# A change to a kernel

A Trainium2 kernel in raw Bass. Each change is traced through the code before it is run; then its result is given, and at the end why.

## The inputs

From the reference program:

~~~python
kernel_name = 'mk_hybrid_d1_jaxref_r4_5c62de'
~~~

The reference program's inputs, by name, type and shape:

~~~text
L0_attn_a_x: float32 [4, 512, 512]
L0_attn_a_gamma: float32 [512]
L0_attn_a_beta: float32 [512]
L0_attn_a_W1: float32 [128, 512]
L0_attn_a_b1: float32 [128]
L0_attn_a_W2: float32 [64, 128]
L0_attn_a_b2: float32 [64]
L0_attn_a_W3: float32 [1, 64]
L0_attn_a_b3: float32 [1]
L0_attn_a_Wqkv: float32 [192, 512]
L0_attn_a_bqkv: float32 [192]
L0_attn_a_Wout: float32 [512, 64]
L0_attn_a_bout: float32 [512]
L0_attn_b_W_attn: float32 [512, 1536]
L0_attn_b_W_proj: float32 [512, 512]
L0_attn_b_lambda_q1: float32 [512]
L0_attn_b_lambda_k1: float32 [512]
L0_attn_b_lambda_q2: float32 [512]
L0_attn_b_lambda_k2: float32 [512]
L0_ffn_w_gate_up: float32 [4096, 512]
L0_ffn_w_down: float32 [512, 2048]
~~~

## The kernel

This version passes the check below. Parts that the changes do not touch are left out, as marked.

~~~python
from collections import Counter
from contextlib import ExitStack
import concourse.bass as bass
from concourse import mybir
ALU = mybir.AluOpType
ACT = mybir.ActivationFunctionType
AX = mybir.AxisListType
F32 = mybir.dt.float32
F32R = mybir.dt.float32r
BF16 = mybir.dt.bfloat16
F16 = mybir.dt.float16
P = 128
B, S, D = 4, 512, 512
NT = S // P
ND = D // P
F1, F2 = 128, 64
TOPK = max(1, int(S * 0.1))
HA, KA = 32, 64
# ... lines 19 to 23 left out
MASKED = -1e30
TAKEN = -3e38
SENTINEL = 3e38
KEPT_ABOVE = -2.9e38
PAD = (-TOPK) % 8
HALVES = 6
STACK = 16 * (HALVES + 1)
# ... lines 31 to 33 left out
    def wait_ge(self, sem, value):
        if value > self.seen.get(sem.name, 0):
            self.engine.wait_ge(sem, value)
            self.seen[sem.name] = value
class Chain:
    def __init__(self, queue, sem):
        self.queue, self.sem, self.count = queue, sem, 0
# ... lines 41 to 46 left out
    for step in order:
# ... lines 48 to 52 left out
def build(nc, d):
    with ExitStack() as ctx:
# ... lines 55 to 61 left out
        def sb(mem, name, shape, dt=F32):
            return mem.enter_context(nc.sbuf_tensor(name, shape, dt))
        k.flag, k.sb = signal, sb
        k.ps = ctx.enter_context(nc.psum_tensor("ps", [P, 8, 512], F32))
# ... lines 66 to 70 left out
        k.x_var, k.x_sd, k.x_r0, k.x_t, k.x_rs = (sb(ctx, "x_" + part, [P, B * NT])
                                                  for part in ("var", "sd", "r0", "t", "rs"))
        k.root_unused = sb(ctx, "root_unused", [P, 1])
        k.dve_chain = Chain(k.dve, signal("dve_chain"))
        k.pool_setup = signal("pool_setup")
        k.ffn_flags, k.ffn_before = {}, {}
        attn_a_mem = ctx.enter_context(ExitStack())
        a = attention_a_memory(k, attn_a_mem)
        pair_mem = ctx.enter_context(ExitStack())
        p = pair_memory(k, pair_mem)
        pair_order = order_of_pairs()
        pair_stage = pairs(k, p, a)
        for step in pair_order:
            for program in pair_stage:
                program(*step)
        pair_mem.close()
# ... lines 87 to 92 stand in the diff
            queue.wait_ge(p.qk_split, B)
            queue.wait_ge(p.v_made, B)
        heads_mem = ctx.enter_context(ExitStack())
        order = order_of_attention_a()
        k.nth = numbered(order)
        heads_stage = attention_a(k, p, a, heads_mem, k.nth)
# ... lines 99 to 105 stand in the diff
        ffn_mem = ctx.enter_context(ExitStack())
        x_added, ffn_stage = feed_forward(k, "ffn1", None, ffn_mem, Freed(a), a.var_made, a.sd_made)
        for step in order[n:] + later_units():
            for program in heads_stage if step[0] in OF_HEADS else ffn_stage:
                program(*step)
        ffn_mem.close()
        load_root(k)
        for queue in queues:
            queue.wait_ge(x_added, NT * UNITS_F)
        x_added = attention_b(k)
        load_root(k)
        for queue in queues:
            queue.wait_ge(x_added, B * NT)
        stored = signal("stored")
        ffn_mem = ctx.enter_context(ExitStack())
        x_added, ffn_stage = feed_forward(k, "ffn2", stored, ffn_mem, AllFree(), signal("ffn2_var_made"),
                                          signal("ffn2_sd_made"))
        for step in first_unit() + later_units():
            for program in ffn_stage:
                program(*step)
        k.sp.wait_ge(stored, 16 * B)
def load_root(k):
    k.act.wait_ge(k.pool_setup, IDENT_READY)
# ... lines 129 to 145 left out
CHUNK = 16
CHUNKS = B * HA // CHUNK
LEAD, KEYS_AHEAD = 36, 1
# ... lines 149 to 151 left out
FIRST_LATER = {0: ("x_low",), 1: ("x_high", "qk"), 3: ("values",), 5: ("qk_low",), 7: ("values_out",)}
NEXT = {8: ("stats_low",), 9: ("stats_high",), 10: ("first_var",), 13: ("first_root",), 14: ("y_low",), 15: ("y_high",),
# ... lines 154 to 157 left out
        48: ("lower_halves",), 49: ("qk",), 52: ("qk_low",), 53: ("values",), 57: ("values_out",)}
N_PAIR, NG = 20, 6
def order_of_pairs():
    order = [step for part in FIRST for step in (("project", 0, part), ("split_w2",))[:1 + (part == "turn1")]]
    order.append(("act_row", 0, 1))
    rounds, behind = [], []
    for tile in range(B * NT):
        b = tile // NT
        for r in range(16):
            at = tile % NT * 16 + r
            order.append(("pair", tile, r))
            if r % 2 and (tile, r) != (B * NT - 1, 15):
                order.append(("act_row", tile + (r + 2) // 16, (r + 2) % 16))
            if r % 2:
                for step in behind:
                    order.append(("layer2", *step))
                    if step[1] == 15:
                        order.append(("sim", step[0]))
                        rounds += [("top", step[0], i) for i in range(8)]
                behind = []
            behind.append((tile, r))
            if r % 2 and rounds and (r > 1 or rounds[0][1] < tile - 1):
                order.append(rounds.pop(0))
            if b == 0:
                order += [("project", 0, part) for part in FIRST_LATER.get(at, ())]
# ... lines 183 to 192 stand in the diff
            order.append(("scores", c, h, pair))
            if pair == 0 and CHUNK * c + h + KEYS_AHEAD < CHUNKS * CHUNK:
                order.append(("own_keys", CHUNK * c + h + KEYS_AHEAD))
            if (h, pair) == (CHUNK - 1, 1):
                places.append(("place", c))
    def place():
        while places and ("scores", places[0][1], CHUNK - 1, 1) not in order[-3:]:
            order.append(places.pop(0))
# ... lines 201 to 206 stand in the diff
            side += [("turn", b + 1, t) for t in range(NT)]
        for i in range(2 * CHUNK):
            keys, h = divmod(i, CHUNK)
            if h % 2 == 0:
                next_maxima()
            order += [("exp", c, keys, h, 0), ("exp", c, keys, h, 1)]
            place()
            if h % 2:
                next_maxima()
            if weighted and h % 2 == 0:
                order.append(weighted.pop(0))
                if order[-1][1:] == (c - 1, 1, CHUNK // 4 - 1, 1) and c % 2 == 0:
                    side[:0] = finish_steps(b - 1)
            if h % 4 == 3:
# ... lines 221 to 226 stand in the diff
                order.append(("early_root",))
    beside = iter(FIRST_ROWS)
    for h in range(CHUNK):
        for keys in range(2):
            order.append(("last_exp", h, keys))
            if weighted:
                order.append(weighted.pop(0))
        order += next(beside, [])
        if h % 4 == 3:
            weighted += [("weighted", CHUNKS - 1, keys, h // 4, j) for keys in range(2) for j in range(2)]
    assert next(beside, None) is None
    order += [("operand", 0, 1), ("operand", 0, 2)] + weighted + side + [("product", 0, 11)]
    for among, steps in FIRST_UNIT:
        order += [(kind, B - 1, t) for kind, t in among] + steps
    return order + first_tail()
OF_HEADS = ("own_keys", "values", "turn", "scores", "place", "exp", "last_exp", "weighted", "divide", "feature",
            "project_a", "early_root")
def finish_steps(b):
    steps = []
    for t in range(NT + 2):
        if t < NT:
            steps.append(("divide", b, t))
        if 1 <= t <= NT:
            steps.append(("feature", b, t - 1))
        if t >= 2:
            steps.append(("project_a", b, t - 2))
    return steps
def attention_a_memory(k, mem):
    a = Core()
    sb, signal = k.sb, k.flag
    a.ks = sb(mem, "ks", [STACK, B, 2, S])
# ... lines 258 to 266 stand in the diff
    a.own_step_made = signal("own_step_made")
    a.x_added = signal("x_added_a")
    a.own_keys_made, a.v_aug_made, a.mask_turned, a.scores_done, a.exp_in, a.ex_made, a.weighted_done = (
        signal(n) for n in ("own_keys_made", "v_aug_made", "mask_turned", "scores_done", "exp_in", "ex_made",
                            "weighted_done"))
    a.var_made, a.sd_made = signal("ffn1_var_made"), signal("ffn1_sd_made")
    return a
class AllFree:
    def rows(self, queue):
        return
    exp_banks = keys = last_banks = exponentials = all = rows
class Freed:
    def __init__(self, a):
        self.a = a
    def rows(self, queue):
        queue.wait_ge(self.a.own_keys_made, CHUNKS * CHUNK)
# ... lines 283 to 298 left out
def pair_memory(k, mem):
    p = Core()
    sb, signal = k.sb, k.flag
    p.key_words = sb(mem, "key_words", [F1, 2, S])
    p.row_words = sb(mem, "row_words", [F1, 2, S])
    p.key_part = sb(mem, "key_part", [F1, 2, S])
    p.row_part = sb(mem, "row_part", [F1, 2, S])
    p.row_bias = sb(mem, "row_bias", [P, 2, S // 2])
    p.w2_t = sb(mem, "w2_t", [F1, F2])
    p.w2_scaled = sb(mem, "w2_scaled", [F1, F2])
    p.w2_minus = sb(mem, "w2_minus", [F1, F2])
    p.w2_hi = sb(mem, "w2_hi", [F1, F2], F16)
    p.w2_lo = sb(mem, "w2_lo", [F1, F2], F16)
    p.b2_twice = sb(mem, "b2_twice", [P, 1])
    p.ones_row = sb(mem, "ones_row", [1, P])
    p.largest = sb(mem, "largest", [F1, 2])
    p.largest_one = sb(mem, "largest_one", [1, 1])
    p.w_scale = sb(mem, "w_scale", [P, 2])
    p.h_scale = sb(mem, "h_scale", [P, B, 2])
# ... lines 318 to 323 stand in the diff
    p.xn_t = sb(mem, "xn_t", [P, ND, S])
    p.gamma = sb(mem, "gamma", [P, ND])
    p.beta = sb(mem, "beta", [P, ND])
    p.w1_t = sb(mem, "w1_t", [P, ND, F1])
    p.b1 = sb(mem, "b1", [F1, 1])
    p.wqkv_t = sb(mem, "wqkv_t", [P, ND, 3 * KA])
    p.b_qk = sb(mem, "b_qk", [P, 1])
    p.b_v = sb(mem, "b_v", [P, KA])
    p.qk_hi = sb(mem, "qk_hi", [P, S], F32R)
    p.qk_lo = sb(mem, "qk_lo", [P, S], F32R)
    p.ln_stats = sb(mem, "ln_stats", [P, NT, 6])
    p.ln_mv = sb(mem, "ln_mv", [P, NT, 2])
    p.ln_var, p.ln_sd, p.ln_r0, p.ln_root, p.ln_t = (sb(mem, "ln_" + part, [P, NT])
                                                     for part in ("var", "sd", "r0", "root", "t"))
    p.x_scale, p.x_shift = (sb(mem, part, [P, NT]) for part in ("x_scale", "x_shift"))
    p.pair_in = sb(mem, "pair_in", [F1, N_PAIR, S])
# ... lines 340 to 343 left out
    p.small, p.small_all = signal("small_pair"), 16 * 5
# ... lines 345 to 360 left out
IDENT_READY, W3_ZERO, ONES_ROW, STACKS_EDGED = 3, 4, 5, 7
# ... lines 362 to 364 left out
def pairs(k, p, a):
    nc, d, ps, x = k.nc, k.d, k.ps, k.x
    pe, dve, act, pool, sp, chain = k.pe, k.dve, k.act, k.pool, k.sp, k.dve_chain
# ... lines 368 to 395 left out
    def scale_of_largest(n, bank, scale):
        dve.wait_ge(p.largest_spread, n + 1)
        chain(nc.vector.tensor_scalar(scale[:, 0:1], ps[:, bank, P:P + 1], LEAST, 1.0 / TOP, ALU.max, ALU.mult))
        chain(nc.vector.reciprocal(scale[:, 0:1], scale[:, 0:1]))
        chain(nc.vector.tensor_scalar(scale[:, 1:2], scale[:, 0:1], -1.0, None, ALU.mult))
    def halves(words):
        return words.bitcast(F16).rearrange("p (s two) -> p s two", two=2)
    for t in range(NT):
        queue = nc.scalar if t % 2 else nc.sync
        queue.dma_start(x[:, t, :], x_dram[0][:, t, :]).then_inc(p.x_in[0][t // 2], 16)
    nc.scalar.dma_start(p.w2_t[:, :], d["w2_t"]).then_inc(p.first_weights, 16)
    nc.scalar.dma_start(p.b1[:, :], d["b1"]).then_inc(p.first_weights, 16)
    for out, name in ((p.gamma, "gamma"), (p.beta, "beta"), (p.w1_t, "w1_t"), (p.wqkv_t, "wqkv_t"), (p.b_qk, "b_qk")):
        nc.sync.dma_start(out[:], d[name]).then_inc(p.weights, 16)
    nc.sync.dma_start(p.b_v[:, :], d["b_v"].partition_broadcast(P)).then_inc(p.weights, 16)
    for half in range(2):
        nc.sync.dma_start(p.b2_twice[F2 * half:F2 * half + F2, :], d["b2"]).then_inc(p.small, 16)
    nc.sync.dma_start(p.b3_all[:, :], d["b3"].partition_broadcast(P)).then_inc(p.small, 16)
    sp.wait_ge(k.pool_setup, W3_ZERO)
    for half in range(2):
        nc.sync.dma_start(p.w3_slide[F2 * half:F2 * half + F2, 30 + half:31 + half], d["w3_t"]).then_inc(p.small, 16)
    for b in range(1, B):
# ... lines 418 to 424 stand in the diff
    pool.wait_ge(k.pool_setup, 1)
    nc.gpsimd.affine_select(out=k.ident[:, :], in_=k.ident[:, :], compare_op=ALU.not_equal, fill=1.0, base=0,
                            pattern=[[-1, P]], channel_multiplier=1).then_inc(k.pool_setup, 1)
    pool.wait_ge(k.pool_setup, 2)
    nc.gpsimd.tensor_copy(k.ident_bf[:, :], k.ident[:, :]).then_inc(k.pool_setup, 1)
    nc.gpsimd.memset(p.w3_slide[:, :], 0.0).then_inc(k.pool_setup, 1)
    pool.wait_ge(k.pool_setup, 4)
    nc.gpsimd.memset(p.ones_row[:, :], 1.0).then_inc(k.pool_setup, 1)
    pool.wait_ge(k.pool_setup, 5)
# ... lines 434 to 439 stand in the diff
            turn_largest(0, 0)
            spread_largest(0, 0)
        elif kind == "project":
            b, part = at
            uses = SIDE_USES * b
            if part in TURNS:
                f = TURNS.index(part)
                pe.wait_ge(p.z_made, b + 1)
                pe.wait_ge(k.pool_setup, IDENT_READY)
                side_free(pe, uses + f)
                for t in range(NT):
                    s = nc.tensor.transpose(ps[:, side(uses + f), t * P:t * P + P], p.z[:, t, f * P:f * P + P],
                                            k.ident[:, :])
                s.then_inc(p.z_turned, 1)
            elif part == "features":
# ... lines 455 to 473 left out
            elif part == "qk":
                side_free(pe, uses + 6)
                for f in range(ND):
                    s = nc.tensor.matmul(ps[:, side(uses + 6), :], p.wqkv_t[:, f, 0:2 * KA], p.xn_t[:, f, :],
                                         start=f == 0, stop=f == ND - 1)
                s.then_inc(p.qk_done, 1)
            elif part == "values":
                side_free(pe, uses + 7)
                for t in range(NT):
                    for f in range(ND):
                        s = nc.tensor.matmul(ps[:, side(uses + 7), t * KA:t * KA + KA], p.xn_t[:, f, t * P:t * P + P],
                                             p.wqkv_t[:, f, 2 * KA:3 * KA], start=f == 0, stop=f == ND - 1)
                s.then_inc(p.v_done, 1)
        elif kind == "pair":
            tile, r = at
            pe.wait_ge(p.small, p.small_all)
# ... lines 490 to 527 left out
    def vector(kind, *at):
        if kind == "split_w2":
# ... lines 530 to 534 left out
            chain(nc.vector.tensor_scalar(p.w2_scaled[:, :], p.w2_t[:, :], p.w_scale[:, 0:1], None, ALU.mult))
            chain(nc.vector.tensor_scalar(p.w2_minus[:, :], p.w2_t[:, :], p.w_scale[:, 1:2], None, ALU.mult))
            chain(nc.vector.tensor_copy(p.w2_hi[:, :], p.w2_minus[:, :]))
            nc.vector.tensor_tensor(p.w2_lo[:, :], p.w2_minus[:, :], p.w2_hi[:, :],
                                    ALU.subtract).then_inc(p.w2_split, 1)
            dve.wait_ge(p.w2_split, 1)
        elif kind == "project":
            b, part = at
            uses = SIDE_USES * b
            if part in ("stats_low", "stats_high", "y_stats_low", "y_stats_high"):
# ... lines 545 to 552 left out
                chain(nc.vector.bn_stats(p.ln_stats[:, 2 * half + 1, :], src(2 * half + 1)))
                nc.vector.bn_aggr(p.ln_mv[:, 2 * half, :], p.ln_stats[:, 2 * half, :])
                chain(nc.vector.bn_aggr(p.ln_mv[:, 2 * half + 1, :], p.ln_stats[:, 2 * half + 1, :]))
# ... lines 556 to 566 left out
            elif part in ("y_low", "y_high", "z_low", "z_high"):
# ... lines 568 to 570 left out
                for t in range(2 * half, 2 * half + 2):
                    s = nc.vector.tensor_scalar(p.z[:, t, :], src[:, t, :], p.ln_mv[:, t, 0:1], p.ln_root[:, t:t + 1],
                                                ALU.subtract, ALU.mult)
                if half or made is p.y_made:
                    s.then_inc(made, 1)
            elif part == "largest":
# ... lines 577 to 579 left out
                chain(nc.vector.tensor_reduce(p.largest[:, 1:2], p.row_part[:, b % 2, :], AX.X, ALU.max,
# ... lines 581 to 585 left out
            elif part == "scale":
                scale_of_largest(b + 1, side(uses + 5), p.h_scale[:, b, :])
                dve.wait_ge(p.small, p.small_all)
                chain(nc.vector.tensor_tensor(p.out_scale[:, b, 0:1], p.h_scale[:, b, 0:1], p.w_scale[:, 0:1], ALU.mult))
# ... lines 590 to 592 left out
            elif part == "lower_halves":
                dve.wait_ge(p.upper_made, 2 * b + 2)
                for words, of in ((p.row_words, p.row_part), (p.key_words, p.key_part)):
                    s = nc.vector.tensor_tensor(halves(words[:, b % 2, :])[:, :, 0], of[:, b % 2, :],
                                                halves(words[:, b % 2, :])[:, :, 1], ALU.subtract)
                s.then_inc(p.words_made, 1)
            elif part == "qk_low":
# ... lines 600 to 603 left out
                nc.vector.scalar_tensor_tensor(p.qk_lo[:, :], ps[:, side(uses + 6), :], p.b_qk[:, 0:1],
                                               p.qk_hi[:, :].bitcast(F32), ALU.add,
                                               ALU.subtract).then_inc(p.qk_split, 1)
            elif part == "values_out":
                dve.wait_ge(p.v_done, b + 1)
                dve.wait_ge(p.weights, p.weights_all)
                for t in range(NT):
                    s = nc.vector.tensor_tensor(a.v_a[:, b, t, :, :].rearrange("p h e -> p (h e)"),
                                                ps[:, side(uses + 7), t * KA:t * KA + KA], p.b_v[:, :], ALU.add)
                s.then_inc(p.v_made, 1)
        elif kind == "pair":
            tile, r = at
            b = tile // NT
            dve.wait_ge(p.words_made, b + 1)
            for g in range(2):
                n = 32 * tile + 2 * r + g
                for i in range(2 if r % 2 and g else 4):
                    dve.wait_ge(p.pair_out, 2 * (n - N_PAIR // 4) + i // 2 + 1)
                    row = tile % NT * P + 32 * (2 * g + i // 2) + 2 * r + i % 2
                    s = nc.vector.tensor_scalar(p.pair_in[:, (4 * n + i) % N_PAIR, :],
                                                p.key_words[:, b % 2, :], p.row_words[:, b % 2, row:row + 1], None,
                                                ALU.min)
# ... lines 626 to 638 stand in the diff
            b, part = at
            uses = SIDE_USES * b
            if part in ("first_var", "second_var"):
                n = 2 * b + (part == "second_var") + 1
                act.wait_ge(p.ln_var_made, n)
                nc.scalar.activation(p.ln_sd[:, :], p.ln_var[:, :], ACT.Sqrt).then_inc(p.ln_sd_made, 1)
            elif part in ("x_low", "x_high"):
                half = part == "x_high"
                act.wait_ge(p.x_shift_made, b + 1)
                act.wait_ge(p.y_made, 2 * b + half + 1)
                for t in range(2 * half, 2 * half + 2):
                    s = nc.scalar.activation(x[:, NT * b + t, :], x[:, NT * b + t, :], ACT.Identity,
                                             bias=p.x_shift[:, t:t + 1], scale=p.x_scale[:, t:t + 1])
                s.then_inc(p.x_plus_y, 1)
            elif part in TURNS:
                f = TURNS.index(part)
# ... lines 655 to 657 left out
                nc.scalar.activation(p.xn_t[:, f, :], ps[:, side(uses + f), :], ACT.Identity, bias=p.beta[:, f:f + 1],
                                     scale=p.gamma[:, f:f + 1]).then_inc(p.xn_made, 1)
            elif part == "row_sum":
# ... lines 661 to 664 left out
                nc.scalar.activation(p.row_part[:, b % 2, :], ps[:, side(uses + 4), :], ACT.Identity,
                                     bias=p.b1[:, 0:1]).then_inc(p.row_sum_made, 1)
# ... lines 667 to 678 left out
            elif part == "row_bias":
# ... lines 680 to 682 left out
                nc.scalar.activation(p.row_bias[:, b % 2, :], ps[:, side(uses + 5), 0:S // 2], ACT.Identity,
                                     bias=p.out_scale[:, b, 2:3],
                                     scale=p.w_scale[:, 0:1]).then_inc(p.row_bias_made, 1)
            elif part == "qk":
# ... lines 687 to 690 left out
                nc.scalar.activation(p.qk_hi[:, :], ps[:, side(uses + 6), :], ACT.Identity,
                                     bias=p.b_qk[:, 0:1]).then_inc(p.qk_hi_made, 1)
        elif kind == "pair":
            tile, r = at
            act.wait_ge(p.small, p.small_all)
            for g in range(2):
# ... lines 697 to 700 left out
                for which in range(2):
                    act.wait_ge(p.pair_out, 2 * n + which + 1)
                    rows = (tile % NT * P + 32 * (2 * g + which) + 2 * r) // 2
                    bias = p.row_bias[:, tile // NT % 2, rows:rows + 1]
                    if r % 2 and g and which:
                        bias = p.out_scale[:, tile // NT, 2:3]
                    nc.scalar.activation(p.pair_mid[:, n % NG, which, :], ps[:, bank + which, :], ACT.Relu,
                                         bias=bias).then_inc(p.mid_made, 1)
        elif kind == "act_row":
            tile, r = at
            b, n = tile // NT, 32 * tile + 2 * r + 1
            act.wait_ge(p.parts_made, b + 1)
            act.wait_ge(p.pair_out, 2 * (n + 1 - N_PAIR // 4))
            for half in range(2):
                row = tile % NT * P + 32 * 3 + 2 * r + half
                s = nc.scalar.activation(p.pair_in[:, (4 * n + 2 + half) % N_PAIR, :], p.key_part[:, b % 2, :],
                                         ACT.Relu, bias=p.row_part[:, b % 2, row:row + 1], scale=-1.0)
            s.then_inc(p.act_row_made, 1)
        elif kind == "sim":
            tile, = at
# ... lines 721 to 737 stand in the diff
        if kind == "project" and at[1] == "qk_low":
            b = at[0]
            sp.wait_ge(p.qk_split, b + 1)
            for u in range(2):
                for t, (q_src, k_src) in enumerate(((p.qk_hi, p.qk_hi), (p.qk_lo, p.qk_hi), (p.qk_hi, p.qk_lo))):
                    for dst, src, first in ((a.qs, q_src, 0), (a.ks, k_src, KA)):
                        at_u = first + 32 * u
                        nc.sync.dma_start(dst[32 * t:32 * t + 32, b, u, :].bitcast(F32),
                                          src[at_u:at_u + 32, :].bitcast(F32)).then_inc(p.stacked[b % 2], 16)
    return tensor, vector, scalar, gpsimd, sync
def attention_a(k, p, a, mem, nth):
    nc, ps, x = k.nc, k.ps, k.x
    pe, dve, act, pool, sp, chain = k.pe, k.dve, k.act, k.pool, k.sp, k.dve_chain
    sb, signal = k.sb, k.flag
    N_EX, N_KEYS = 16, 28
    EXP_BANKS, OUT_BANK, SIDE_BANK = (4, 5), 6, 7
    GROUPS = CHUNK // 4
    first_keys = sb(mem, "first_keys", [STACK, CHUNK, S], F32R)
# ... lines 756 to 758 left out
    v_aug = sb(mem, "v_aug", [P, 2, NT, HA, 3 * GROUPS])
# ... lines 760 to 763 left out
    ao_feat = sb(mem, "ao_feat", [KA + 1, 2, P])
    key_mem = mem.enter_context(ExitStack())
    more_keys = sb(key_mem, "more_keys", [STACK, N_KEYS - CHUNK, S], F32R)
    key_rooms = []
    own_keys_made, v_aug_made, mask_turned = a.own_keys_made, a.v_aug_made, a.mask_turned
    scores_done, exp_in, ex_made, weighted_done = a.scores_done, a.exp_in, a.ex_made, a.weighted_done
    edges_made, mask_t_made, maxes_made, maxes_turned, max_t_made, ao_t_made = (
        signal(n) for n in ("edges_made", "mask_t_made", "maxes_made", "maxes_turned", "max_t_made", "ao_t_made"))
    sums_turned, ao_made, ao_turned, feat_made, out_done = (
        signal(n) for n in ("sums_turned", "ao_made", "ao_turned", "feat_made", "out_done"))
    bank_zero = signal("bank_zero")
    in_place = [signal("maxima_even"), signal("maxima_odd")]
    side_bank, side_before, users, last = {}, {}, 0, {}
    for step in nth:
        if step[0] not in ("turn", "place", "divide", "feature", "project_a"):
            continue
        bank = SIDE_BANK
        if step[0] in ("divide", "feature", "project_a") and step[1] == B - 1:
            bank, users = (SIDE_BANK, EXP_BANKS[1])[users % 2], users + 1
        side_bank[step], side_before[step] = bank, last.get(bank)
        last[bank] = step
    def side_free(step):
        before = side_before[step]
        if before is None:
            if side_bank[step] != SIDE_BANK:
                pe.wait_ge(ex_made, LAST_EXP)
                pe.wait_ge(k.ffn_flags["turned_by_dve"], 4)
        elif before[0] == "turn":
            pe.wait_ge(mask_t_made, nth[before])
        elif before[0] == "place":
            pe.wait_ge(max_t_made, nth[before])
        elif before[0] == "divide":
            pe.wait_ge(ao_made, nth[before])
        elif before[0] == "feature":
# ... lines 798 to 816 stand in the diff
    LAST_EXP, ROOMS = 4 * CHUNK * (CHUNKS - 1), N_EX + N_KEYS - CHUNK
    def nth_exp(c, keys, h, j):
        return 2 * (CHUNK * (2 * c + keys) + h) + j
    def own_keys(n):
        i = n % N_KEYS
        return first_keys[:, i, :] if i < CHUNK else more_keys[:, i - CHUNK, :]
    def nth_pair(h, keys):
        return LAST_EXP + 2 * h + keys
    def room(h, keys):
        i = (4 * h + 2 * keys + N_EX) % ROOMS
        return key_rooms[0][:, i - N_EX:i - N_EX + 2, :] if i >= N_EX else ex[:, i:i + 2, :]
    def values_of(c, keys, h, j):
        if c == CHUNKS - 1:
            return room(h, keys)[:, j, :]
        return ex[:, nth_exp(c, keys, h, j) % N_EX, :]
    def room_free(h, keys):
# ... lines 833 to 838 left out
    def tensor(kind, *at):
        step = (kind, *at)
        if kind == "turn":
# ... lines 842 to 844 left out
            pe.wait_ge(a.mask_made, NT * b + NT)
            for i in range(NT):
                s = nc.tensor.transpose(bank[:, i * P:i * P + P], a.mask[:, NT * b + i, t * P:t * P + P],
                                        k.ident_bf[:, :])
            s.then_inc(mask_turned, 1)
        elif kind == "scores":
# ... lines 851 to 854 left out
            if h == 0:
                pe.wait_ge(a.mask_made, NT * b + NT)
                for t in range(2 * pair, 2 * pair + 2):
                    nc.tensor.matmul(ps[:, t, :], k.ident_bf[:, :], a.mask[:, NT * b + t, :], start=True, stop=True)
            for t in range(2 * pair, 2 * pair + 2):
                s = nc.tensor.matmul(ps[:, t, :], a.qs[:, b, u, t * P:t * P + P], own_keys(n),
# ... lines 861 to 869 left out
        elif kind == "exp":
# ... lines 871 to 878 left out
            nc.tensor.matmul(ps[:, EXP_BANKS[j], :], own_keys(n)[:, t * P:t * P + P], a.qs[:, b, u, :],
                             start=False, stop=True, skip_group_check=True).then_inc(exp_in, 1)
        elif kind == "last_exp":
# ... lines 882 to 885 left out
            if not key_rooms:
                key_mem.close()
                key_rooms.append(sb(mem, "key_rooms", [P, N_KEYS - CHUNK, S]))
# ... lines 889 to 894 left out
            for t in range(2 * keys, 2 * keys + 2):
                s = nc.tensor.matmul(ps[:, t, :], own_keys(n)[:, t * P:t * P + P], a.qs[:, B - 1, 1, :],
                                     start=False, stop=True, skip_group_check=True)
            s.then_inc(exp_in, 1)
        elif kind == "weighted":
# ... lines 900 to 902 left out
            pe.wait_ge(bank_zero, 1)
# ... lines 904 to 908 left out
            for column in range(4):
                h = 4 * group + column
                s = nc.tensor.matmul(ps[32 * column:32 * column + 3 * GROUPS, OUT_BANK, :],
                                     v_aug[:, b % 2, 2 * keys + j, CHUNK * (c % 2) + h, :],
                                     values_of(c, keys, h, j),
                                     start=(keys, group, j) == (0, 0, 0), stop=(keys, group, j) == (1, GROUPS - 1, 1))
# ... lines 915 to 923 left out
        elif kind == "feature":
# ... lines 925 to 927 left out
            nc.tensor.transpose(ps[0:KA, side_bank[step], 0:P], ao[:, t % 2, :, :].rearrange("p h e -> p (h e)"),
                                k.ident[:, :]).then_inc(ao_turned, 1)
        elif kind == "project_a":
            b, t = at
            pe.wait_ge(feat_made, nth["feature", b, t])
            pe.wait_ge(edges_made, EDGES)
            side_free(step)
            nc.tensor.matmul(ps[:, side_bank[step], :], ao_feat[:, t % 2, :], a.wout_t[:, :], start=True,
                             stop=True).then_inc(out_done, 1)
    def vector(kind, *at):
        step = (kind, *at)
        if kind == "early_root":
            dve.wait_ge(a.x_added, 2 * NT)
            x_rsqrt(k, a.var_made, a.sd_made, 1, EARLY_ROWS)
        elif kind == "scores":
            c, h, pair = at
            dve.wait_ge(scores_done, 2 * (CHUNK * c + h) + pair + 1)
# ... lines 945 to 950 stand in the diff
            parts = sums[:, :, :, 0:3 * GROUPS].rearrange("p u c (g e) -> p u c g e", e=3)
            den = r_den[:, :].rearrange("p (u g c) -> p u c g", u=2, c=4)
            out = ao[:, t % 2, :, :].rearrange("p (u g c) e -> p u c g e", u=2, c=4)
            dve.wait_ge(sums_turned, nth[step])
            dve.wait_ge(ao_made, nth[step] - 1)
            dve.wait_ge(ao_turned, nth[step] - 2)
            chain(nc.vector.reciprocal(den, parts[:, :, :, :, 2]))
            for e in range(2):
                s = nc.vector.tensor_tensor(out[:, :, :, :, e], parts[:, :, :, :, e], den, ALU.mult)
            s.then_inc(ao_made, 1)
        elif kind == "project_a":
            b, t = at
            dve.wait_ge(out_done, nth[step])
            nc.vector.tensor_tensor(x[:, NT * b + t, :], x[:, NT * b + t, :], ps[:, side_bank[step], :],
                                    ALU.add).then_inc(a.x_added, 1)
            dve.wait_ge(a.x_added, nth[step])
            x_statistics(k, NT * b + t)
    def scalar(kind, *at):
        step = (kind, *at)
        if kind == "turn":
# ... lines 971 to 992 left out
            room_free(h, keys)
            act.wait_ge(exp_in, nth_pair(h, keys) + 1)
            nc.scalar.activation(room(h, keys), ps[:, 2 * keys:2 * keys + 2, :], ACT.Exp,
                                 scale=2.0 ** -0.5).then_inc(ex_made, 1)
        elif kind == "weighted" and at[1:] == (1, GROUPS - 1, 1):
            c = at[0]
            act.wait_ge(weighted_done, 4 * GROUPS * (c + 1))
            if c >= 3:
                act.wait_ge(sums_turned, nth["divide", (c - 3) // 2, NT - 1])
            nc.scalar.activation(ao_t[:, c % 3, :], ps[:, OUT_BANK, :], ACT.Copy).then_inc(ao_t_made, 1)
        elif kind == "feature":
            b, t = at
            act.wait_ge(ao_turned, nth[step])
            nc.scalar.activation(ao_feat[0:KA, t % 2, :], ps[0:KA, side_bank[step], 0:P],
                                 ACT.Copy).then_inc(feat_made, 1)
# ... lines 1008 to 1013 stand in the diff
                pool.wait_ge(own_keys_made, own_keys_so_far[0])
                pool.wait_ge(v_aug_made, 4 * b + g)
                nc.gpsimd.tensor_copy(of_group(v_aug[:, b % 2], g)[:, :, :, 3 * g:3 * g + 2],
                                      of_group(a.v_a[:, b], g)).then_inc(v_aug_made, 1)
# ... lines 1018 to 1024 stand in the diff
            if n >= N_KEYS:
                before, h_before = divmod(n - N_KEYS, CHUNK)
                pool.wait_ge(exp_in, nth_exp(before, 1, h_before, 1) + 1)
            nc.gpsimd.tensor_scalar(own_keys(n), a.ks[:, c // 2, c % 2, :], a.own_step[:, h:h + 1], None,
                                    ALU.mult).then_inc(own_keys_made, 1)
            own_keys_so_far[0] = n + 1
    own_keys_so_far = [0]
    def v_aug_so_far(n):
        before = list(nth)[:list(nth).index(("own_keys", n))]
        return 4 * sum(step[0] == "values" for step in before)
    def sync(kind, *at):
        if kind == "place":
            c, = at
            sp.wait_ge(max_t_made, c + 1)
            sp.wait_ge(scores_done, 2 * CHUNK * (c + 1))
            nc.sync.dma_start(a.qs[96:STACK, c // 2, c % 2, :].bitcast(F32),
                              max_t[:, :].bitcast(F32)).then_inc(in_place[c % 2], 16)
    return tensor, vector, scalar, gpsimd, sync
def of_group(values, g):
    if len(values.shape) == 5:
        values = values.rearrange("p w t h e -> p (w t) h e")
    return values.rearrange("p t (u g c) e -> p (t u) g c e", u=2, c=4)[:, :, g]
# ... lines 1047 to 1063 left out
        self.queue, self.before = queue, before
    def wait_ge(self, sem, value):
        if value > 0:
            self.queue.wait_ge(sem, value + self.before.get(sem.name, 0))
# ... lines 1068 to 1086 left out
    order = [("root", 0), ("load_up", 0), ("load_down", 0), ("load_up", 1), ("load_down", 1)] + split(0) + load_up(2)
# ... lines 1088 to 1094 left out
def later_units():
    order, held = [], [[("difference", 0, 4)], [("operand", 0, 4)], [("inner_low", 0), ("low_high", 0), ("low_low", 0)]]
    for s in range(1, UNITS_F):
        side = [[], []]
# ... lines 1099 to 1114 left out
        if s == NI - 4 or s == NI - 2:
            side[0].append(("difference", 1, 1 if s == NI - 4 else 2))
        after = {n: [("operand", 1, 8 if n == 4 else n)] if s == NI - 1 else [] for n in (1, 2, 3, 4)}
# ... lines 1118 to 1130 left out
def feed_forward(k, name, stored, mem, freed, var_made, sd_made):
    nc, d, ps, x = k.nc, k.d, k.ps, k.x
# ... lines 1133 to 1182 left out
        before = 3 * s - plain_to(s - 1) if s else 0
# ... lines 1184 to 1216 left out
        at = (slice(0, 2), slice(2, 2 + tiles), slice(3, 7))[part]
# ... lines 1218 to 1295 left out
    def vector(kind, *at):
# ... lines 1297 to 1299 left out
        elif kind == "norm":
# ... lines 1301 to 1305 left out
            for t in range(NT):
                n = NT * b + t
                i = nc.vector.tensor_scalar(z[:, t, :], x[:, n, :], k.x_mv[:, n, 0:1], k.x_rs[:, n:n + 1],
                                            ALU.subtract, ALU.mult)
# ... lines 1310 to 1316 left out
        elif kind == "difference":
            p, n = at
            if n == 1:
                dve.wait_ge(z_turned, 2 * ND * (p + 1))
                wait_for_turned(dve, 2 * p + 1, 1)
                i = nc.vector.tensor_tensor(t_1, b_12, b_11, ALU.subtract)
            elif n == 2:
                wait_for_turned(dve, 2 * p + 1, 2)
                dve.wait_ge(difference_made, 4 * p + 1)
                i = nc.vector.tensor_tensor(t_2, b_22, t_1, ALU.subtract)
            elif n == 3:
                dve.wait_ge(operand_hi, hi_of(p, 8))
                wait_for_low(dve, p, 8)
                i = nc.vector.tensor_tensor(t_3, b_22, b_12, ALU.subtract)
            else:
# ... lines 1332 to 1334 left out
                i = nc.vector.tensor_tensor(t_4, b_21, t_2, ALU.subtract)
            i.then_inc(difference_made, 1)
        elif kind == "operand" and at[1] not in LOW_BY_POOL:
# ... lines 1338 to 1343 left out
            nc.vector.tensor_tensor(b_lo[:, place(n)], operand_of[n], b_hi[:, place(n)].bitcast(F32),
                                    ALU.subtract).then_inc(lo_by_dve, 1)
# ... lines 1346 to 1397 left out
        elif kind in ("low_high", "low_low"):
# ... lines 1399 to 1402 left out
            nc.vector.tensor_tensor(in_lo[:, b, s % 2, :], inner[:, :],
                                    in_hi[:, b, s % 2, :].bitcast(F32),
                                    ALU.subtract).then_inc(in_made, 1)
# ... lines 1406 to 1479 left out
    def gpsimd(kind, *at):
        if kind == "sums":
# ... lines 1482 to 1491 left out
            nc.gpsimd.tensor_tensor(sums[:, 2], gate[:, 0:2], up[:, 0:2], ALU.subtract).then_inc(sums_made, 1)
            pool.wait_ge(sums_made, made + 2)
            nc.gpsimd.tensor_tensor(sums[:, 1], sums[:, 0], gate[:, 0:2], ALU.subtract).then_inc(sums_made, 1)
            pool.wait_ge(sums_made, made + 3)
            nc.gpsimd.tensor_tensor(sums[:, 3], gate[:, 2:4], sums[:, 1], ALU.subtract).then_inc(sums_made, 1)
            pool.wait_ge(sums_made, made + 4)
        elif kind == "split":
# ... lines 1499 to 1502 left out
            nc.gpsimd.tensor_tensor(lo, source, hi.bitcast(F32), ALU.subtract).then_inc(w_lo_made, 1)
        elif kind == "split_down":
# ... lines 1505 to 1507 left out
            nc.gpsimd.tensor_tensor(d_lo[:, s // 2 % 2, s % 2, :], raw_down[:, s % 2, :],
                                    d_hi[:, s // 2 % 2, s % 2, :].bitcast(F32),
                                    ALU.subtract).then_inc(down_lo_made, 1)
        elif kind == "operand" and at[1] in LOW_BY_POOL:
            p, n = at
            pool.wait_ge(operand_hi, hi_of(p, n))
            nc.gpsimd.tensor_tensor(b_lo[:, place(n)], operand_of[n], b_hi[:, place(n)].bitcast(F32),
                                    ALU.subtract).then_inc(lo_by_pool, 1)
# ... lines 1516 to 1551 left out
def order_of_attention_b():
    order, side, light, divisions, due, half_done, held = [], [], [], [], [], [], []
# ... lines 1554 to 1557 left out
    def divide(n, piece, m):
        order.append(("divide_b", n, piece))
        if n % UNITS_B == UNITS_B - 1 and piece % 2:
            held.append((m + 2, ("project_b", n // UNITS_B, piece // 2)))
    def advance():
        if half_done:
            step = half_done.pop()
            order.append((*step, 1))
            if step[0] == "project_b":
                light.append(("stats_b", step[1], step[2]))
            return
        step = side.pop(0)
        if step[0] in ("values_b", "product_b", "project_b"):
            order.append((*step, 0))
            half_done.append(step)
            return
        order.append(step)
        if step[0] == "sums_b":
            n, = step[1:]
            divisions.extend((n, piece) for piece in range(2 * NT))
            if n == UNITS - 1:
# ... lines 1579 to 1581 left out
                for t in range(NT):
                    order.append(("last_b", t))
                    order.extend([("early_b", 3)] if t == 0 else [("stats_b", B - 1, t - 1)])
                    order.extend(step for step in (next(last, None), next(last, None)) if step)
                order.append(("stats_b", B - 1, NT - 1))
# ... lines 1587 to 1589 left out
    side, due = turned_steps(0)[:ND], turned_steps(0)[ND:]
# ... lines 1591 to 1594 left out
    order.append(("query_scale",))
# ... lines 1596 to 1598 left out
    side, due = due[:NT // 2], due[NT // 2:]
    while side or half_done:
        advance()
    order.append(("load_projection",))
# ... lines 1603 to 1605 left out
    for m in range(TILES * (UNITS + 1) + LAG + HU + 4):
# ... lines 1607 to 1627 left out
        while held and held[0][0] <= m:
            step = held.pop(0)[1]
            if step[0] == "sums_b":
                side.insert(0, step)
            else:
                side.append(step)
        order += [step for step in (next(own, None),) if step]
        if i == 2 and 1 <= n <= UNITS:
            order.append(("place_b", n - 1))
        order += [step for step in (next(rows, None),) if step]
        if (i - LAG - HU) % HU == 0:
            step = next(sums, None)
            if step:
                if step[1:] == (UNITS - 1, NT - 1):
                    order += [("early_b", 0), step, ("early_b", 1)]
                else:
                    order.append(step)
# ... lines 1645 to 1650 left out
        if divisions and (i % 2 or n % UNITS_B == 1):
            divide(*divisions.pop(0), m)
        if light and (i % 2 == 0 or i < NT):
            order.append(light.pop(0))
    while side or light or half_done:
        if light:
            order.append(light.pop(0))
# ... lines 1658 to 1660 left out
def attention_b(k):
    nc, d, ps, x = k.nc, k.d, k.ps, k.x
    pe, dve, act, pool, sp, chain = k.pe, k.dve, k.act, k.pool, k.sp, k.dve_chain
# ... lines 1664 to 1667 left out
    order = order_of_attention_b()
    nth = numbered(order)
    small, qk_weights, v_weights, proj_weights = (
# ... lines 1671 to 1685 left out
    for step in order:
        if step[0] in ("turn_b", "place_b", "sums_b") or (
                step[0] in ("values_b", "product_b", "project_b") and step[3] == 0):
# ... lines 1689 to 1694 left out
        before = side_before[key]
# ... lines 1696 to 1709 left out
    with ExitStack() as mem:
        sb = k.sb
# ... lines 1712 to 1735 left out
        nc.sync.dma_start(lam_in[:, :, :], d["lambdas"]).then_inc(small, 16)
        nc.sync.dma_start(q2_row[:, :], d["q2_row"]).then_inc(small, 16)
        nc.sync.dma_start(q1_col[:, :], d["q1_col"]).then_inc(small, 16)
# ... lines 1739 to 1883 left out
        def vector(kind, *at):
            step = (kind, *at)
            if kind == "norm_b":
# ... lines 1887 to 1889 left out
                nc.vector.tensor_scalar(z[:, t, :], x[:, i, :], k.x_mv[:, i, 0:1], k.x_rs[:, i:i + 1], ALU.subtract,
                                        ALU.mult).then_inc(zb_made, 1)
            elif kind == "query_scale":
                dve.wait_ge(small, 16 * 3)
# ... lines 1894 to 1898 left out
                nc.vector.tensor_tensor(lam[:, 0:1], lam[:, 3:4], lam[:, 2:3], ALU.subtract).then_inc(lam_made, 1)
# ... lines 1900 to 1904 left out
            elif kind == "product_b" and at[2]:
# ... lines 1906 to 1909 left out
                nc.vector.scalar_tensor_tensor(lo[:, i, :], ps[:, side_bank[step[:3]], :], scale,
                                               hi[:, i, :].bitcast(F32), ALU.mult, ALU.subtract).then_inc(lo_made, 1)
# ... lines 1912 to 1921 left out
            elif kind == "divide_b":
# ... lines 1923 to 1926 left out
                chain(nc.vector.reciprocal(sums_sb[:, part], sums_sb[:, part]))
# ... lines 1928 to 2018 left out
        for step in order:
            for program in (tensor, vector, scalar, gpsimd, sync):
                program(*step)
    return x_added
def layout(inputs):
# ... lines 2024 to 2038 left out
    a["b_qk"] = of("attn_a_bqkv")[:2 * KA, None]
    a["b_v"] = of("attn_a_bqkv")[2 * KA:]
# ... lines 2041 to 2043 left out
    a["own_head"] = np.concatenate([np.repeat(one, 2, axis=0)] * (HALVES // 2) + [one])
# ... lines 2045 to 2070 left out
~~~

## The check

Each version is built for the chip and then run in the instruction-level simulator with its race detector on. The run must end, and the outputs must be finite and agree with the reference within bounds. A version can fail by a data race, a semaphore race, a deadlock, NaN or inf, wrong values, a read of memory that it has not written, or a refusal by the build. The simulator fills memory that was never written with NaN and refuses most reads of bytes that still belong to an earlier tile. The race detector takes semaphore waits and drains, with what follows from them, as order. Queue order serves between TensorE's matmuls and transposes, except in the row-tile case below; on another engine it does not order a compute instruction's write after an earlier compute instruction's read, whatever the distance. It also counts as data races, when nothing orders them, two engines on one PSUM bank and 32-partition quadrant, reads included; two matmuls from different row tiles of one tiling mode into one bank and quadrant; and two Pool instructions in which different Q7 cores both read or both write the same 16 partitions, the cores being counted from each operand's start partition. A wait on an engine's compute instruction covers its earlier compute instructions. Most reads of SBUF or PSUM bytes last written under another tensor's name are refused, padding included.

## Change 1, to the kernel above

~~~diff
--- before.py
+++ after.py
@@ -87,6 +87,7 @@
         for queue in queues:
             queue.wait_ge(p.mid_read, 512)
             queue.wait_ge(p.sim_copied, B * NT)
+            queue.wait_ge(a.mask_made, B * NT - 1)
             queue.wait_ge(p.x_plus_y, 2 * B)
             queue.wait_ge(p.stacked[0], 16 * 24)
             queue.wait_ge(p.stacked[1], 16 * 24)
@@ -99,7 +100,7 @@
         for n, step in enumerate(order):
             if step == ("load_up", 0):
                 break
-            for program in heads_stage:
+            for program in pair_stage if step[0] == "top" else heads_stage:
                 program(*step)
         heads_mem.close()
         attn_a_mem.close()
@@ -183,10 +184,10 @@
             if b + 1 < B:
                 order += [("project", b + 1, part) for part in NEXT.get(at, ())]
     order += [("layer2", *step) for step in behind] + [("sim", B * NT - 1)]
-    return order + rounds + [("top", B * NT - 1, i) for i in range(8)]
+    return order + rounds
 def order_of_attention_a():
-    order = [("own_keys", n) for n in range(KEYS_AHEAD)] + [("values", 0)] + [("turn", 0, t) for t in range(NT)]
-    side, weighted, places = [], [], []
+    order = [("own_keys", n) for n in range(KEYS_AHEAD)]
+    side, weighted, places, last_tile = [], [], [], [("top", B * NT - 1, i) for i in range(8)]
     maxima = iter([(c, h, pair) for c in range(CHUNKS) for h in range(CHUNK) for pair in range(2)])
     def next_maxima():
         for c, h, pair in [at for at in (next(maxima, None),) if at]:
@@ -201,6 +202,10 @@
     for i in range(LEAD):
         next_maxima()
         place()
+        if i >= LEAD - 2 * NT and i % 2:
+            order.append(("turn", 0, (i - LEAD + 2 * NT) // 2))
+        if i == 2 * CHUNK - 4:
+            order.append(("values", 0))
     for c in range(CHUNKS - 1):
         b = c // 2
         if c % 2 == 0 and b + 1 < B:
@@ -221,6 +226,8 @@
                 weighted += [("weighted", c, keys, h // 4, j) for j in range(2)]
             if side and i % 2:
                 order.append(side.pop(0))
+            if c == 0 and i % 4 == 2:
+                order.append(last_tile.pop(0))
             if (c % 2, i) == (0, 16) and b + 1 < B:
                 order.append(("values", b + 1))
             if (c, i) == (CHUNKS - 2, 4):
@@ -258,9 +265,10 @@
     a.mask = sb(mem, "mask", [P, B * NT, S], BF16)
     a.v_a = sb(mem, "v_a", [P, B, NT, HA, 2])
     a.qs = sb(mem, "qs", [STACK, B, 2, S], F32R)
-    a.own_head = sb(mem, "own_head", [STACK, CHUNK])
     a.own_step = sb(mem, "own_step", [STACK, CHUNK])
     a.wout_t = sb(mem, "wout_t", [KA + 1, D])
+    a.last_sim = sb(mem, "last_sim", [P, S + PAD])
+    a.last_best = sb(mem, "last_best", [P, 8])
     a.small = signal("small_a")
     a.small_all = 16 * 3
     a.mask_made = signal("mask_made")
@@ -318,6 +326,7 @@
     p.out_scale = sb(mem, "out_scale", [P, B, 3])
     p.sim = sb(mem, "sim", [P, 2, S + PAD])
     p.best = sb(mem, "best", [P, 8])
+    p.own_head = sb(mem, "own_head", [STACK, CHUNK])
     p.w3_slide = sb(mem, "w3_slide", [P, 62])
     p.b3_all = sb(mem, "b3_all", [P, 1])
     p.z = sb(mem, "z", [P, NT, D])
@@ -418,7 +427,7 @@
         for half in range(2):
             nc.sync.dma_start(x[:, NT * b + 2 * half:NT * b + 2 * half + 2, :],
                               x_dram[b][:, 2 * half:2 * half + 2, :]).then_inc(p.x_in[b][half], 16)
-    nc.sync.dma_start(a.own_head[:, :], d["own_head"]).then_inc(a.small, 16)
+    nc.sync.dma_start(p.own_head[:, :], d["own_head"]).then_inc(a.small, 16)
     nc.sync.dma_start(a.wout_t[0:KA, :], d["wout_t"]).then_inc(a.small, 16)
     nc.sync.dma_start(a.wout_t[KA:KA + 1, :], d["bout"]).then_inc(a.small, 16)
     nc.gpsimd.memset(k.ident[:, :], 0.0).then_inc(k.pool_setup, 1)
@@ -434,6 +443,10 @@
     nc.gpsimd.memset(a.qs[96:STACK, :, :, :].bitcast(F32), 0.0).then_inc(k.pool_setup, 1)
     pool.wait_ge(k.pool_setup, 6)
     nc.gpsimd.memset(a.ks[96:STACK, :, :, :], 1.0).then_inc(k.pool_setup, 1)
+    def sim_of(tile):
+        return a.last_sim[:, :] if tile == B * NT - 1 else p.sim[:, tile % 2, :]
+    def best_of(tile):
+        return a.last_best[:, :] if tile == B * NT - 1 else p.best[:, :]
     def tensor(kind, *at):
         if kind == "split_w2":
             pe.wait_ge(k.pool_setup, ONES_ROW)
@@ -626,13 +639,18 @@
                 s.then_inc(p.pair_in_made, 1)
         elif kind == "top":
             tile, i = at
-            w = tile % 2
+            sim, best = sim_of(tile), best_of(tile)
+            if (tile, i) == (0, 0):
+                dve.wait_ge(a.small, a.small_all)
+                nc.vector.tensor_copy(a.own_step[:, 0:1], p.own_head[:, 0:1])
+                nc.vector.tensor_tensor(a.own_step[:, 1:CHUNK], p.own_head[:, 1:CHUNK], p.own_head[:, 0:CHUNK - 1],
+                                        ALU.subtract).then_inc(a.own_step_made, 1)
             if i < 7:
                 dve.wait_ge(p.sim_made, tile + 1)
-                chain(nc.vector.max(p.best[:, :], p.sim[:, w, :]))
-                chain(nc.vector.match_replace(p.sim[:, w, :], p.best[:, :], p.sim[:, w, :], TAKEN))
+                chain(nc.vector.max(best, sim))
+                chain(nc.vector.match_replace(sim, best, sim, TAKEN))
             else:
-                nc.vector.tensor_scalar(a.mask[:, tile, :], p.sim[:, w, 0:S], KEPT_ABOVE, MASKED, ALU.is_gt,
+                nc.vector.tensor_scalar(a.mask[:, tile, :], sim[:, 0:S], KEPT_ABOVE, MASKED, ALU.is_gt,
                                         ALU.mult).then_inc(a.mask_made, 1)
     def scalar(kind, *at):
         if kind == "project":
@@ -721,17 +739,17 @@
             w = tile % 2
             act.wait_ge(p.mid_read, 32 * tile + 32)
             act.wait_ge(a.mask_made, tile - 1)
-            nc.scalar.activation(p.sim[:, w, 0:S], ps[:, 6 + w, :], ACT.Identity, bias=p.b3_all[:, 0:1],
+            nc.scalar.activation(sim_of(tile)[:, 0:S], ps[:, 6 + w, :], ACT.Identity, bias=p.b3_all[:, 0:1],
                                  scale=p.out_scale[:, tile // NT, 1:2]).then_inc(p.sim_copied, 1)
     def gpsimd(kind, *at):
         if kind == "sim":
             tile, = at
-            w = tile % 2
+            sim = sim_of(tile)
             pool.wait_ge(k.pool_setup, STACKS_EDGED)
             pool.wait_ge(a.mask_made, tile - 1)
-            nc.gpsimd.memset(p.sim[:, w, S:S + PAD], SENTINEL)
+            nc.gpsimd.memset(sim[:, S:S + PAD], SENTINEL)
             pool.wait_ge(p.sim_copied, tile + 1)
-            nc.gpsimd.affine_select(out=p.sim[:, w, 0:S], in_=p.sim[:, w, 0:S], compare_op=ALU.not_equal, fill=0.0,
+            nc.gpsimd.affine_select(out=sim[:, 0:S], in_=sim[:, 0:S], compare_op=ALU.not_equal, fill=0.0,
                                     base=(tile % NT) * P, pattern=[[-1, S]],
                                     channel_multiplier=1).then_inc(p.sim_made, 1)
     def sync(kind, *at):
@@ -798,19 +816,6 @@
             pe.wait_ge(feat_made, nth[before])
         else:
             pe.wait_ge(a.x_added, nth[before])
-    dve.wait_ge(a.small, a.small_all)
-    nc.vector.tensor_copy(a.own_step[:, 0:1], a.own_head[:, 0:1])
-    nc.vector.tensor_tensor(a.own_step[:, 1:CHUNK], a.own_head[:, 1:CHUNK], a.own_head[:, 0:CHUNK - 1],
-                            ALU.subtract).then_inc(a.own_step_made, 1)
-    nc.vector.memset(ps[:, OUT_BANK, :], 0.0).then_inc(bank_zero, 1)
-    pool.wait_ge(a.small, a.small_all)
-    pool.wait_ge(k.pool_setup, STACKS_EDGED)
-    nc.gpsimd.memset(v_aug[:, :, :, :, :], 0.0).then_inc(edges_made, 1)
-    for g in range(GROUPS):
-        pool.wait_ge(edges_made, g + 1)
-        nc.gpsimd.memset(of_group(v_aug, g)[:, :, :, 3 * g + 2:3 * g + 3], 1.0).then_inc(edges_made, 1)
-    pool.wait_ge(edges_made, GROUPS + 1)
-    nc.gpsimd.memset(ao_feat[KA:KA + 1, :, :], 1.0).then_inc(edges_made, 1)
     EDGES = GROUPS + 2
     pe.wait_ge(a.small, a.small_all)
     act.wait_ge(a.small, a.small_all)
@@ -945,6 +950,8 @@
             dve.wait_ge(maxes_turned, c - 1)
             nc.vector.tensor_reduce(maxes[:, c % 2, 2 * pair:2 * pair + 2, h], ps[:, 2 * pair:2 * pair + 2, :], AX.X,
                                     ALU.max).then_inc(maxes_made, 1)
+            if at == (0, 8, 0):
+                nc.vector.memset(ps[:, OUT_BANK, :], 0.0).then_inc(bank_zero, 1)
         elif kind == "divide":
             b, t = at
             sums = ps[:, side_bank[step], 0:2 * P].rearrange("p (u c r) -> p u c r", u=2, r=32)
@@ -1008,6 +1015,13 @@
     def gpsimd(kind, *at):
         if kind == "values":
             b, = at
+            if b == 0:
+                nc.gpsimd.memset(v_aug[:, :, :, :, :], 0.0).then_inc(edges_made, 1)
+                for g in range(GROUPS):
+                    pool.wait_ge(edges_made, g + 1)
+                    nc.gpsimd.memset(of_group(v_aug, g)[:, :, :, 3 * g + 2:3 * g + 3], 1.0).then_inc(edges_made, 1)
+                pool.wait_ge(edges_made, GROUPS + 1)
+                nc.gpsimd.memset(ao_feat[KA:KA + 1, :, :], 1.0).then_inc(edges_made, 1)
             pool.wait_ge(weighted_done, 8 * GROUPS * (b - 1))
             pool.wait_ge(edges_made, EDGES)
             for g in range(GROUPS):
@@ -1018,7 +1032,6 @@
         elif kind == "own_keys":
             n, = at
             c, h = divmod(n, CHUNK)
-            pool.wait_ge(edges_made, EDGES)
             pool.wait_ge(a.own_step_made, 1)
             pool.wait_ge(own_keys_made, n)
             pool.wait_ge(v_aug_made, v_aug_so_far(n))
~~~

### Trace

1. The hunks in order:
   - Transition: every queue also waits `a.mask_made` 15. The heads loop sends "top" steps to `pair_stage`.
   - Orders: the tile 15 rounds leave `order_of_pairs` and go into chunk 0 of attention A. `("values", 0)` and the four `("turn", 0, t)` move into the LEAD loop.
   - Attention A memory: `own_head` goes; `last_sim` [P, 517] and `last_best` [P, 8] come.
   - Pair memory: gains `own_head`, and its DMA target follows.
   - Pairs: `sim_of` and `best_of` pick buffers. `own_step` is computed at top (0, 0). ACT and Pool "sim" use `sim_of`.
   - Heads: the start block goes. The bank 6 memset moves behind scores (0, 8, 0), the `v_aug`/`ao_feat` edges move into values 0, and `own_keys` loses its edges wait.

2. Are exactly 15 masks made in the pair stage? Rounds for a tile are queued at its `("sim", tile)` inside the loop. Tile 15's last layer2 is still in `behind` when the loop ends, and the closing line adds only its sim. Tile 14's rounds are queued at tile 15, r=1. Pops come at r=3,5,...,15, which is seven, so `("top", 14, 7)` remains and `return order + rounds` emits it. It is the last DVE step of the stage and brings `mask_made` to 15. The wait value matches.

3. Is pair memory safe to reuse? The old block computed `own_step` after all tops, so `own_step_made` once implied that the tops were finished. Now it fires at tile 0. The new wait for 15 on all queues replaces that: it is met by DVE's last pair-stage instruction and covers the earlier ones, `p.sim`, `p.best` and `p.own_head` reads included. Pool's tile 14 select precedes `sim_made` 15, which the tile 14 tops waited on. Tile 15's Pool select and its tops use only `a.` buffers.

4. Who writes `last_sim` before its first read? ACT writes 0:512 and increments `sim_copied` to 16. Pool memsets 512:517, waits `sim_copied` 16, then its select increments `sim_made` to 16. DVE's top waits `sim_made` 16. `max` reads 517 columns, all written. `last_best` is written by `max`, and `chain` orders it before `match_replace`. The last op writes `a.mask[:, 15, :]` from columns 0:512.

5. Do all eight tops run, and in time? With c=0, i%4==2 gives i=2,6,10,...,30, eight pops of an eight-entry list. They precede `("load_up", 0)`, since the row steps come in the last-exp part, so the first loop handles them. The mask is needed at 16 by scores of b=3 (c=6, h=0) and by turn 3 (chunk 4). DVE reaches the tops in chunk 0, and they wait only for `sim_made`. No cycle.

6. `own_step`: DVE waits `a.small` 48. The three DMAs are issued by SP during setup, behind the `W3_ZERO` wait, which Pool's own setup satisfies. The copy writes column 0 and the subtract columns 1:16, both inputs starting at partition 0. The increment on the second covers the first. Pool waits `own_step_made` 1 before `own_keys`. Does Pool lose the `STACKS_EDGED` wait guarding `a.ks[96:STACK]`? Its "sim" branch has `pool.wait_ge(k.pool_setup, STACKS_EDGED)` earlier on that queue. The dropped `a.small` wait served no Pool operand: PE still waits it for `wout_t`.

7. Pool edges now sit among `own_keys`. The Trainium skill's GPSIMD page warns that consecutive Pool instructions are no barrier between cores. `own_keys` writes partitions 0:112 and the `v_aug` memsets 0:128, both starting at 0, so they use the same cores. The `ao_feat` memset starts at 64 and uses another core for 64:80. Before it stands `pool.wait_ge(edges_made, GROUPS + 1)`, covering the `v_aug` memsets and all earlier `own_keys`. After it `pool.wait_ge(edges_made, EDGES)` waits for 6: 1 + 4 + 1. Closed on both sides.

8. Is `v_aug` complete before use? values 0 comes at i=28, before any exp or weighted step. It does all edges, waits `own_keys_made` so far, then copies four groups. `v_aug_so_far(n)` is derived from the actual order: 0 for early keys, 4 after values 0 and until values 1. For values 0 `weighted_done` has a negative value, which `wait_ge` skips. The `v_aug_made` wait of "weighted" is in left-out lines. project_a still waits `edges_made` 6.

9. Bank 6: the last earlier user is sim 14. All queues waited `sim_copied` 16 and `mid_read` 512. No printed heads step touches bank 6 before "weighted", where PE waits `bank_zero` 1. scores (0, 8, 0) is maximum 16 of the 36 in the lead, so DVE reaches it. The memset is fp32, legal in PSUM, and unordered with nothing on that bank.

10. Bank 7: turns come at i=29,31,33,35 with t=0,1,2,3. scores (0, 15, 1) is at i=31. At i=32 `order[-3:]` is turn 1, scores (1, 0, 0), own_keys 17, so place 0 lands there, one trip earlier than before. The bank order is turn 0, turn 1, place 0, turn 2, turn 3. `side_before` is built from this order: place 0 waits `mask_t_made` 2 and turn 2 waits `max_t_made` 1. Does that form a cycle? The maxima need the DVE reduction of scores already issued, and turn 1's copy needs only its own transpose as far as printed. No cycle shows. Turn 0 meets bank 7 after `sim_copied` 16.

11. When `a` memory is reused, is `last_sim` finished? own_keys 127 waits for the exp of pair n=99 (c=6), which PE issues after scores (6, 0), where it waited `mask_made` 16. So `Freed.rows` covers DVE's last read of `last_sim`. The other guards are left out.

12. Space: `a` grows by 2068 + 32 - 64 = 2036 bytes. The heads total cannot be formed, since `ex`, `mask_t`, `ao_t` and others are in left-out lines. The printed large ones are 32768 (`first_keys`), 12288 (`v_aug`) and 24576 (`more_keys`), on top of 32768 for `x` and about 57 KiB for `a`. The limit may be near, yet nothing printed exceeds it. The same growth shifts the heads buffers by about 2 KiB under the feed-forward buffers. Whether each feed-forward buffer's guard still matches what lies beneath is decided in left-out lines.

13. Weighing: the riskiest new access is reuse of pair memory after `own_step_made` became early; `queue.wait_ge(a.mask_made, B * NT - 1)` closes it. `last_sim` is closed by `sim_made` 16, and `ao_feat` by the `edges_made` waits. What remains open is space and the shifted overlay, neither shown to fail. The forecast is a pass, with a data race or a space refusal as the residual risks.

Verdict before the run: it passes the check (chance of passing: 73 in 100).

### Result

The version passed the check.

## Why change 1 passed

A near version failed with a data race:

~~~text
RaceCondition: Single-core race (core 0)
WRITE(first_keys) without proper synchronization with prior op READ(sim) which is DVE instruction #2240, but this WRITE is only synchronized with DVE instructions through #2237.
Prior Instruction I-20873 : DVE TensorScalarPtr wait:S[dve_chain]>=300 out=[dt.bfloat16@mask_set+7168:[[8192, 128], [1, 512]]] in=[dt.float32@sim_set:[[1034, 128], [1, 512]], -290000000000000000000000000000000000000, -1000000000000000000000000000000] op0=AluOpType.is_gt reverse0=False op1=AluOpType.mult reverse1=False apply_transpose=False is_tensor_scalar_addr=False is_scalar_tensor_tensor=False is_tensor_tensor_scan=False negate_second_output=False  update:S[mask_made]++1
[cut]
~~~

From that version to this one:

~~~diff
--- before.py
+++ after.py
@@ -88,4 +88,5 @@
             queue.wait_ge(p.mid_read, 512)
             queue.wait_ge(p.sim_copied, B * NT)
+            queue.wait_ge(a.mask_made, B * NT - 1)
             queue.wait_ge(p.x_plus_y, 2 * B)
             queue.wait_ge(p.stacked[0], 16 * 24)
~~~

The easiest place to break is the reuse of pair memory. Before the change, `own_step` was computed on DVE after every "top" step. Pool's `pool.wait_ge(a.own_step_made, 1)` therefore also covered the last reads of `p.sim`. Now `own_step` is made at top (0, 0), so that wait proves nothing about later tiles.

`queue.wait_ge(a.mask_made, B * NT - 1)` replaces it. Tile 14's last top, emitted by `return order + rounds`, is the pair stage's final DVE instruction and raises `mask_made` to 15. Tile 15 uses `a.last_sim` and `a.last_best`, outside the freed memory.

The near version lacks only that line. Its message names the mask write at offset 7168 = 14 × 512, read from `sim` at offset 0 (tile 14, w = 0), as DVE #2240. The write to `first_keys` was ordered only through #2237. That writer is likely Pool's `own_keys`, because the message is cut. The deciding rule comes from the check's description and the message: a write over reused bytes must be ordered after an earlier compute instruction's read by a wait or an explicit drain, or by what follows from them, and a wait on an engine's compute instruction covers that engine's earlier compute instructions.

On a chip. No chip run of this version is shown, and a pass in the simulator leaves that open.

The trace in hindsight. The forecast was right. Steps 2 and 3 decided it: the count of 15 and the loss of cover from the early `own_step_made`. Step 12 is false in "about 57 KiB for `a`": the printed tensors are 3 × 16384 + 4096 + 64 + 2048 + 2068 + 32 = 57460 bytes, 56.1 KiB. The other recounted numbers hold, among them 2036 bytes of growth, `place` one trip earlier, and `edges_made` 6. Step 12 left the space total and the feed-forward overlay to left-out lines, and steps 8, 10 and 11 also leaned on such lines. The pass settles these doubts for the build and the simulator.

To carry over. When a producer step is moved earlier, check what its semaphore covered by coming late, and find a wait that still reaches the last reader of memory about to be reused. Recount that wait's value from the actual step order.
